# A change to a kernel

A Trainium2 kernel in raw Bass. Each change is traced through the code before it is run; then its result is given, and at the end why.

## The inputs

The reference program's inputs, by name, type and shape:

~~~text
L0_attn_Z_in: float32 [4, 256, 256]
L0_attn_A_l: float32 [32, 32]
L0_attn_r_l: float32 [1]
L0_attn_B_l: float32 [32, 32]
L0_attn_C_l: float32 [32, 32]
L0_ffn_rn_pre1: float32 [256]
L0_ffn_rn_pre2: float32 [256]
L0_ffn_rn_post1: float32 [256]
L0_ffn_rn_post2: float32 [256]
L0_ffn_rn_post: float32 [256]
L0_ffn_w_gate: float32 [256, 1024]
L0_ffn_w_up: float32 [256, 1024]
L0_ffn_w_down: float32 [1024, 256]
L0_ffn_router_w: float32 [256, 8]
L0_ffn_router_scale: float32 [256]
L0_ffn_per_expert_scale: float32 [8]
L0_ffn_we_gate: float32 [8, 256, 128]
L0_ffn_we_up: float32 [8, 256, 128]
L0_ffn_we_down: float32 [8, 128, 256]
L1_attn_w_dkv: float32 [128, 256]
L1_attn_w_q: float32 [256, 256]
L1_attn_w_uk: float32 [256, 128]
L1_attn_w_uv: float32 [256, 128]
L1_attn_w_o: float32 [256, 256]
L1_ffn_wg: float32 [256, 8]
L1_ffn_w1: float32 [8, 128, 256]
L1_ffn_w2: float32 [8, 256, 128]
~~~

## The kernel

This version passes the check below. Parts that the changes do not touch are left out, as marked.

~~~python
from collections import namedtuple
from contextlib import ExitStack
import concourse.bass as bass
from concourse import mybir
F32 = mybir.dt.float32
F32R = mybir.dt.float32r
U32 = mybir.dt.uint32
ALU = mybir.AluOpType
ACT = mybir.ActivationFunctionType
AX = mybir.AxisListType
P = 128
D = 256
# ... lines 13 to 17 left out
E = 8
# ... lines 19 to 24 left out
SA = 32
HEADS = 16
HD = D // HEADS
SLOT = 32
SEQ = 256
LAG = 2
STAGES = ["ffn0", "attn0", "ffn0", "ffn1", "attn1", "ffn1"]
WA = 2 * D + 2 * P + D + D + 2 * D
# ... lines 33 to 38 stand in the diff
N_SETUP = 6
def program(nc, x_in, w0, w1, wr, pre, posts, att0, r0, ident_in, cap_in, iota_in, wa, sel_in, bias_in, out,
            stages=STAGES):
    with ExitStack() as ctx:
        def sb(name, shape, dt=F32):
            return ctx.enter_context(nc.sbuf_tensor(name, shape, dt))
        def sem(name):
            return ctx.enter_context(nc.semaphore(name))
        ps = ctx.enter_context(nc.psum_tensor("ps", [P, 8, 512], F32))
# ... lines 48 to 61 left out
        ident = sb("ident", [P, P])
# ... lines 63 to 68 left out
        macc = sb("macc", [P, BT, D])
# ... lines 70 to 104 left out
        with ExitStack() as first:
            def sb0(name, shape, dt=F32R):
                return first.enter_context(nc.sbuf_tensor(name, shape, dt))
            w0u_h = sb0("w0u_h", [P, U0, KC, 2, P])
            w0u_l = sb0("w0u_l", [P, U0, KC, 2, P])
            w0d_h = sb0("w0d_h", [P, U0, D])
# ... lines 111 to 117 stand in the diff
        qh = sb("qh", [P, 2, BLK], F32R)
        ql = sb("ql", [P, 2, BLK], F32R)
        kh, kl = ah, al
# ... lines 121 to 136 stand in the diff
        pre_s = sem("pre_weights_loaded")
        const_s = sem("consts_loaded")
        stage_s = [sem(f"stage_loaded{i}") for i in range(NST)]
        out_s = sem("out_stored")
        setup_pool = sem("setup_pool")
# ... lines 142 to 207 left out
        v_ps = sem("v_in_psum")
        v_s = sem("v_ready")
        st_ps = sem("stack_in_psum")
        sta_s = sem("stack_by_act")
# ... lines 212 to 221 stand in the diff
        rec_s = sem("softmax_reciprocal")
        on_s = sem("out_normed")
        o2_ps = sem("out_normed_t_in_psum")
        oth_s = sem("out_hi")
        otl_s = sem("out_lo")
        y_ps = sem("attn1_out_in_psum")
        yt_s = sem("attn1_tile_added")
        block = ctx.enter_context(nc.Block())
        plan, blocks = [], {"ffn0": 0, "ffn1": 0, "attn0": 0, "attn1": 0}
        for s, kind in enumerate(stages):
            plan.append(Stage(s, kind, 2 * s, blocks[kind] * (2 if kind == "attn0" else 1),
                              stages[s - 1] if s else None, stages[s + 1] if s + 1 < len(stages) else None,
                              blocks["ffn0"], blocks["ffn1"]))
            blocks[kind] += 2
        f0, norms = blocks["ffn0"], 2 * len(stages)
        routed = {}
        for st in plan:
            if st.kind.startswith("ffn"):
                for b in range(2):
                    routed[st.kind, st.k + b] = len(routed)
        def zt_count(p):
            return sum(1 for st in plan if st.kind != "attn0" for b in range(2) if st.p + b <= p)
        def units(st, b, kind):
            return {"ffn0": U0, "ffn1": U1}[kind] * ({"ffn0": st.d0, "ffn1": st.d1}[kind] + b * (st.kind == kind))
        def before(st, b):
            return st.kind if b else st.before
        blocks_before_attn1 = [st.d1 for st in plan if st.kind == "attn1"][0] if "attn1" in stages else 0
        def prepare_at(st, b):
            return 5 if b == 0 else 4
# ... lines 251 to 266 stand in the diff
        def _(sp):
            def load_x(b):
                sp.dma_start(x[:, BT * b:BT * (b + 1), :],
                             x_in[BLK * b:BLK * (b + 1), :].rearrange("(t p) d -> p t d", p=P)).then_inc(x_in_s[b], 16)
# ... lines 271 to 278 left out
            if "attn1" in stages:
# ... lines 280 to 282 left out
                sp.dma_start(sel_raw, sel_in.rearrange("p a b c -> p (a b c)")).then_inc(sel_in_s, 16)
                sp.dma_start(bias[:, :], bias_in).then_inc(sel_in_s, 16)
# ... lines 285 to 289 left out
        @block.gpsimd
        def _(pool):
# ... lines 292 to 296 left out
            def ln_scale(p):
                if p >= norms:
                    return
                kind = stages[p // 2]
                if kind == "ffn0":
# ... lines 302 to 318 left out
            def split_squares(fb, count):
                for k, st in enumerate(st for st in plan if st.kind == "attn0"):
# ... lines 321 to 328 left out
            def hidden_lo(st, b):
                for c in range(U1):
# ... lines 331 to 335 left out
                    nc.gpsimd.tensor_tensor(al[:, slot, :], act32[:, n % 2, :], ah[:, slot, :].bitcast(F32),
                                            ALU.subtract).then_inc(al1_s, 1)
# ... lines 338 to 345 left out
                    if st.k + b == 1 and c >= U1 - WL and "attn1" in stages:
                        i = c - (U1 - WL)
                        cols = slice(i * WA // WL, (i + 1) * WA // WL)
                        if i == 0:
# ... lines 350 to 355 stand in the diff
                    if st.kind == "ffn1":
# ... lines 357 to 362 stand in the diff
                        moe_rms(st.k + b)
                        sum_rms(st.k + b)
                if st.kind == "ffn1" and st.k == 0 and "attn1" in stages:
                    pool.wait_ge(wal_s, WL)
# ... lines 367 to 372 stand in the diff
                pe.matmul(o, lh, rh, start=start, stop=False, **kw)
                pe.matmul(o, ll, rh, start=False, stop=False, **kw)
                return pe.matmul(o, lh, rl, start=False, stop=stop, **kw)
            def transposes(p):
                pe.wait_ge(z_s, p + 1)
                if p == 0:
                    pe.wait_ge(ident_s, 16)
                for kc in range(KC):
                    for t in range(BT):
                        mm = pe.transpose(ps[:, kc, t * P:(t + 1) * P], z2[:, p % 2, t, kc * P:(kc + 1) * P],
                                          ident[:, :])
                mm.then_inc(zt_s, 1)
            def logits_t(which, bank, first):
                if first:
                    pe.wait_ge(wr_split, 1)
                for kc in range(KC):
                    mm = split3(ps[:, bank, :], wr_h[:, which, kc, :], wr_l[:, which, kc, :],
                                zh[:, kc, :], zl[:, kc, :], kc == 0, kc == KC - 1)
                mm.then_inc(lgt_ps_s, 1)
            def logits(bank, n):
                pe.wait_ge(lgt_s, n + 1)
                for t in range(BT):
                    mm = pe.transpose(ps[:, bank, t * E:(t + 1) * E], lgt[:, t * P:(t + 1) * P], ident[0:E, 0:E])
                mm.then_inc(lg_ps_s, 1)
# ... lines 397 to 403 left out
            def block_start(st, b):
# ... lines 405 to 408 left out
                if before(st, b) != "attn1":
# ... lines 410 to 414 left out
            def ffn0(st):
                k = st.k
                for b in range(2):
                    for c in range(U0):
# ... lines 419 to 428 left out
                        for g in range(2):
                            for kc in range(KC):
                                mm = split3(ps[:, 2 * (n % 2) + g, :], w0u_h[:, c, kc, g, :], w0u_l[:, c, kc, g, :],
                                            zh[:, kc, :], zl[:, kc, :], kc == 0, kc == KC - 1)
                        mm.then_inc(gu_s, 1)
# ... lines 434 to 444 left out
            def down0(n):
# ... lines 446 to 458 left out
                base = 4 if c < J0 or (c - J0) % 2 else 6
                for t in range(BT):
                    o = ps[:, base + t // 2, (t % 2) * D:(t % 2 + 1) * D]
                    start = (c == 0 and t % 2 == 0) if c < J0 else True
                    mm = split3(o, ah[:, n % NA, t * P:(t + 1) * P], al[:, n % NA, t * P:(t + 1) * P],
                                w0d_h[:, c, :], w0d_l[:, c, :], start, c >= J0 - 1, skip_group_check=c < J0)
                mm.then_inc(down_s, 1)
            def ffn1(st):
                k = st.k
                for b in range(2):
                    for c in range(U1):
                        n, fb = U1 * (k + b) + c, k + b
                        last_out = before(st, b) == "attn1"
                        if c == 0:
                            block_start(st, b)
                            if last_out:
                                out_back(3, 0)
                                out_back(3, 1)
# ... lines 477 to 482 left out
                            if last_out:
                                out_turn(3, 0)
                                out_turn(3, 1)
                        if c == 1 and last_out:
                            out_project(3, 0)
                            out_project(3, 1)
# ... lines 489 to 493 left out
                        for kc in range(KC):
                            mm = split3(ps[:, n % 3, :], w1_h[:, c, kc * P:(kc + 1) * P], w1_l[:, c, kc * P:(kc + 1) * P],
                                        zh[:, kc, :], zl[:, kc, :], kc == 0, kc == KC - 1)
                        mm.then_inc(h1_s, 1)
# ... lines 498 to 501 left out
            def down1(n):
# ... lines 503 to 506 left out
                if "attn1" in stages and n == U1 * 2:
                    pe.wait_ge(yt_s, 8)
                for t in range(BT):
                    mm = split3(ps[:, 6 - 2 * (n % 2) + t // 2, (t % 2) * D:(t % 2 + 1) * D],
                                ah[:, slot, t * P:(t + 1) * P], al[:, slot, t * P:(t + 1) * P],
                                w1_h[:, c, D:], w1_l[:, c, D:], True, True)
                mm.then_inc(down1_s, 1)
            def attn1(st):
                p = st.p
                for b in range(2):
                    block_start(st, b)
                    if b:
                        out_back(1, 0)
                        out_back(1, 1)
# ... lines 521 to 523 left out
                    for m in range(2):
                        for kc in range(KC):
                            w = W_Q + kc * D + m * P
                            mm = split3(ps[:, 2 + m, :], wa_h[:, w:w + P], wa_l[:, w:w + P], zh[:, kc, :], zl[:, kc, :],
                                        kc == 0, kc == KC - 1)
                        mm.then_inc(q_ps, 1)
                        if b:
                            for t in range(2):
                                (out_project if m else out_turn)(1, t)
                    for kc in range(KC):
                        w = W_C + kc * P
                        mm = split3(ps[:, 0, :], wa_h[:, w:w + P], wa_l[:, w:w + P], zh[:, kc, :], zl[:, kc, :],
                                    kc == 0, kc == KC - 1)
                    mm.then_inc(c_ps, 1)
# ... lines 538 to 547 left out
                    for t in range(BT):
                        mm = split3(ps[:, 7 * (1 - t // 2), (t % 2) * D:(t % 2 + 1) * D], ch[:, t * P:(t + 1) * P],
                                    cl[:, t * P:(t + 1) * P], wa_h[:, W_V:W_V + D], wa_l[:, W_V:W_V + D], True, True)
                    mm.then_inc(v_ps, 1)
                    for s in range(4, HEADS):
                        stack(b, s)
                        if s == 11:
# ... lines 555 to 592 stand in the diff
                        step(3, 1)
            def stack(b, s):
                half, i = divmod(s, HEADS // 2)
                m, pair = divmod(i, 4)
                if half == 0:
# ... lines 598 to 606 left out
                if s >= 4:
                    done = (HEADS * b + s - 4) // 2 + 1
                    pe.wait_ge(std_s if s % 2 else sta_s, done)
                hi, lo = (qh, ql) if half == 0 else (kh, kl)
                pe.matmul(ps[:, 1 + s % 4, :], sel[:, 2 * half, pair, :], hi[:, m, :], start=True, stop=False)
                pe.matmul(ps[:, 1 + s % 4, :], sel[:, 2 * half + 1, pair, :], lo[:, m, :], start=False, stop=True)\
                  .then_inc(st_ps, 1)
# ... lines 614 to 644 stand in the diff
            def out_back(n, t):
                pe.wait_ge(ot_s, 4 * (n + 1))
                if n:
                    pe.wait_ge(yt_s, 2 * n + t * (1 - n % 2))
# ... lines 649 to 652 left out
                for g in range(4):
                    mm = pe.transpose(ps[:, out_bank(n, t), g * P:(g + 1) * P], ot[n % 2][:, g, t * P:(t + 1) * P],
                                      ident[:, :])
                mm.then_inc(ob_ps, 1)
            def out_turn(n, t):
                pe.wait_ge(on_s, 2 * n + t + 1)
                for kc in range(KC):
                    mm = pe.transpose(ps[:, out_bank(n, t), kc * P:(kc + 1) * P], on[:, t, kc * P:(kc + 1) * P],
                                      ident[:, :])
                mm.then_inc(o2_ps, 1)
            def out_project(n, t):
                pe.wait_ge(oth_s, 2 * n + t + 1)
                pe.wait_ge(otl_s, 2 * n + t + 1)
                for kc in range(KC):
                    w = W_O + kc * D
                    mm = split3(ps[:, out_bank(n, t), 0:D], oth[:, t, kc, :], otl[:, t, kc, :],
                                wa_h[:, w:w + D], wa_l[:, w:w + D], kc == 0, kc == KC - 1)
                mm.then_inc(y_ps, 1)
            def attn0(st):
# ... lines 672 to 674 left out
                for b in range(2):
# ... lines 676 to 692 left out
                    for i in range(2):
                        pe.wait_ge(px_s, k + 2 * b + i + 1)
                        for c in range(2):
                            mm = pe.matmul(ps[:, 4 + i, c * D:(c + 1) * D], z[0:SA, 2 * i, c * P:(c + 1) * P],
                                           pxs[:, i, :], start=True, stop=True)
                        mm.then_inc(sc_ps_s, 1)
                    if b:
                        pe.wait_ge(x_s[0], st.s + 1)
                        if st.after:
                            pe.wait_ge(mt_s, k + 4)
                            transposes(p + 2)
                    for i in range(2):
                        pe.wait_ge(mt_s, k + 2 * b + i + 1)
                        pe.wait_ge(attz_s, k + 2 * b + i + 1)
                        for dt in range(2):
                            for c in range(2):
                                mm = pe.matmul(ps[:, 6 + i, dt * D:(dt + 1) * D], mt[:, i, c, dt * P:(dt + 1) * P],
                                               att[:, i, c, :], start=c == 0, stop=c == 1)
                        mm.then_inc(o0_s, 1)
# ... lines 712 to 715 left out
            for st in plan:
                {"ffn0": ffn0, "ffn1": ffn1, "attn0": attn0, "attn1": attn1}[st.kind](st)
            last = st._replace(before=st.kind, d0=f0, d1=blocks["ffn1"])
            left_downs(last, 0)
        @block.scalar
        def _(act):
            def weights_hi(u):
                act.wait_ge(stage_s[u % NST], 16 * (u // NST + 1))
                raw = stage[:, u % NST, :]
                if u < U0:
                    if u == 0:
                        act.wait_ge(pre_s, 16)
                    for kc in range(KC):
                        nc.scalar.activation(w0u_h[:, u, kc, :, :], raw[:, kc * D:(kc + 1) * D], ACT.Copy,
                                             scale=pre_c[:, int(u >= J0), kc:kc + 1])
                    nc.scalar.activation(w0d_h[:, u, :], raw[:, 2 * D:3 * D], ACT.Copy).then_inc(w_hi, 1)
                else:
                    nc.scalar.activation(w1_h[:, u - U0, :], raw[:, 0:2 * D], ACT.Copy).then_inc(w_hi, 1)
            def z_hi(p):
                act.wait_ge(zt_s, zt_count(p))
                for kc in range(KC):
                    a = nc.scalar.activation(zh[:, kc, :], ps[:, kc, :], ACT.Copy)
                a.then_inc(zh_s, 1)
# ... lines 739 to 745 left out
            def logits_t_out(n, bank):
                act.wait_ge(lgt_ps_s, n + 1)
                nc.scalar.activation(lgt, ps[0:E, bank, :], ACT.Copy).then_inc(lgt_s, 1)
            def exps(n):
                act.wait_ge(lsh_s, n + 1)
                nc.scalar.activation(lex[:, :, :], lsh[:, :, :], ACT.Exp).then_inc(lex_s, 1)
# ... lines 752 to 756 left out
            def act_hi(n):
# ... lines 758 to 760 left out
                nc.scalar.activation(ah[:, n % NA, :], act32[:, n % 2, :], ACT.Copy).then_inc(ah_s, 1)
# ... lines 762 to 768 left out
            def ffn0(st):
                p, k = st.p, st.k
                for b in range(2):
                    for c in range(U0):
                        n, fb = U0 * (k + b) + c, k + b
                        if c == 0 and before(st, b) != "attn0":
                            left_hi(st, b)
                            z_hi(p + b)
# ... lines 777 to 796 left out
                if st.after is None:
# ... lines 798 to 800 left out
            def ffn1(st):
                p, k = st.p, st.k
                for b in range(2):
                    for c in range(U1):
                        n, fb = U1 * (k + b) + c, k + b
                        if c == 0:
                            left_hi(st, b)
                            if before(st, b) != "attn1":
                                z_hi(p + b)
                            if before(st, b) == "attn1":
                                out_hi(3, 0)
                                out_hi(3, 1)
# ... lines 813 to 820 left out
                        if c == 0 and before(st, b) == "attn1":
# ... lines 822 to 830 left out
                        if fb == 1 and c == 2 and "attn1" in stages:
                            act.wait_ge(wa_s, 16)
                            nc.scalar.activation(wa_h[:, :], wa_raw, ACT.Copy).then_inc(wah_s, 1)
                        if fb == 1 and c == 4 and "attn1" in stages:
                            act.wait_ge(sel_in_s, 32)
                            nc.scalar.activation(sel[:, :, :, :].rearrange("p a b c -> p (a b c)"), sel_raw,
                                                 ACT.Copy).then_inc(sel_s, 1)
            def attn1(st):
                p = st.p
                for b in range(2):
                    if b == 0:
                        z_hi(p)
                    for m in range(2):
                        act.wait_ge(q_ps, 2 * b + m + 1)
                        nc.scalar.activation(qh[:, m, :], ps[:, 2 + m, :], ACT.Copy, scale=-(HD ** -0.5))\
                          .then_inc(qh_s, 1)
                        if b and m == 0:
                            out_hi(1, 0)
                            out_hi(1, 1)
                    act.wait_ge(c_ps, b + 1)
                    nc.scalar.activation(ch[:, :], ps[:, 0, :], ACT.Copy).then_inc(ch_s, 1)
                    for m in range(2):
                        act.wait_ge(k_ps, 2 * b + m + 1)
                        nc.scalar.activation(kh[:, m, :], ps[:, 5 + m, :], ACT.Copy).then_inc(kh_s, 1)
                    for s in range(0, HEADS, 2):
# ... lines 856 to 893 stand in the diff
                    act.wait_ge(ob_ps, 2 * (g // 4 - 1))
                nc.scalar.activation(ot[g // 4 % 2][:, g % 4, :], ps[:, pv_bank(g), g % 2 * SEQ:(g % 2 + 1) * SEQ], ACT.Copy).then_inc(ot_s, 1)
            def out_hi(n, t):
                act.wait_ge(o2_ps, 2 * n + t + 1)
                nc.scalar.activation(oth[:, t, :, :].rearrange("p c q -> p (c q)"), ps[:, out_bank(n, t), 0:D], ACT.Copy)\
                  .then_inc(oth_s, 1)
            def attn0(st):
# ... lines 901 to 903 left out
                for b in range(2):
                    for i in range(2):
# ... lines 906 to 911 left out
                        nc.scalar.activation(mt[:, i, :, :], ps[:, i, :], ACT.Copy).then_inc(mt_s, 1)
# ... lines 913 to 920 left out
                if st.after:
                    z_hi(st.p + 2)
            act.dma_start(pre_c[:, :, :], pre).then_inc(pre_s, 16)
            act.dma_start(ident[:, :], ident_in).then_inc(ident_s, 16)
            act.dma_start(wr_raw[:, :, :, :], wr).then_inc(const_s, 16)
            act.dma_start(a0[:, :], att0).then_inc(const_s, 16)
            act.dma_start(r0c[:, :], r0.partition_broadcast(P)).then_inc(const_s, 16)
# ... lines 928 to 932 left out
            for st in plan:
                {"ffn0": ffn0, "ffn1": ffn1, "attn0": attn0, "attn1": attn1}[st.kind](st)
        @block.vector
        def _(dve):
            steps = {"tk": 0}
            step = sem("setup_dve")
            V = nc.vector
            def weights_lo(u):
                dve.wait_ge(w_hi, u + 1)
                raw = stage[:, u % NST, :]
                if u < U0:
                    for kc in range(KC):
                        V.scalar_tensor_tensor(w0u_l[:, u, kc, :, :].rearrange("p g m -> p (g m)"), raw[:, kc * D:(kc + 1) * D],
                                               pre_c[:, int(u >= J0), kc:kc + 1],
                                               w0u_h[:, u, kc, :, :].rearrange("p g m -> p (g m)").bitcast(F32),
                                               ALU.mult, ALU.subtract)
                    V.tensor_tensor(w0d_l[:, u, :], raw[:, 2 * D:3 * D], w0d_h[:, u, :].bitcast(F32),
                                    ALU.subtract).then_inc(w_lo, 1)
                else:
                    V.tensor_tensor(w1_l[:, u - U0, :], raw[:, 0:2 * D], w1_h[:, u - U0, :].bitcast(F32),
                                    ALU.subtract).then_inc(w_lo, 1)
            def router_weights():
# ... lines 955 to 957 left out
                for kc in range(KC):
                    V.tensor_scalar(wr_raw[:, 0, kc, :], wr_raw[:, 0, kc, :], pre_c[:, 2, kc:kc + 1], ROOT,
                                    ALU.mult, ALU.mult).then_inc(step, 1)
                dve.wait_ge(step, KC)
                V.tensor_copy(wr_h[:, :, :, 0:E], wr_raw[:, :, :, :]).then_inc(step, 1)
                dve.wait_ge(step, 1 + KC)
                V.tensor_tensor(wr_l[:, :, :, 0:E], wr_raw[:, :, :, :], wr_h[:, :, :, 0:E].bitcast(F32),
                                ALU.subtract).then_inc(wr_split, 1)
# ... lines 966 to 1004 left out
            def shift_logits(n, bank, top):
# ... lines 1006 to 1012 left out
                V.tensor_tensor(lsh[:, :, :], lg[:, :, :], mx[:, :, 0:1].broadcast_to([P, BT, E]),
                                ALU.subtract).then_inc(lsh_s, 1)
# ... lines 1015 to 1026 left out
            def expert_weights(n, kind, slot):
# ... lines 1028 to 1041 left out
                else:
                    V.tensor_scalar(gs1[:, :, :], gs[:, :, :], 1.0, None, ALU.add).then_inc(step, 1)
                    steps["f1"] = steps.get("f1", 0) + 1
                    dve.wait_ge(step, 1 + KC + 2 * steps["f1"] - 1)
                    V.tensor_tensor(gs1[:, :, :], gs1[:, :, :], gs[:, :, :], ALU.subtract).then_inc(step, 1)
                    dve.wait_ge(step, 1 + KC + 2 * steps["f1"])
# ... lines 1048 to 1173 left out
            def ffn1(st):
                p, k = st.p, st.k
                for b in range(2):
                    for c in range(U1):
                        n, fb = U1 * (k + b) + c, k + b
                        after_ffn0, after_attn1 = (before(st, b) == kind for kind in ("ffn0", "attn1"))
                        if c == 0:
# ... lines 1181 to 1185 left out
                            if after_attn1:
                                out_lo(3, 0)
                                out_lo(3, 1)
# ... lines 1189 to 1192 left out
                        if c == 1 and after_attn1:
                            out_add(st.p - 2, 3, 0)
                            out_add(st.p - 2, 3, 1)
# ... lines 1196 to 1206 left out
                if st.after is None:
                    for i in (3, 2, 1):
                        acc1(U1 * (k + 2) - i)
            def stage_of(fb):
                return [st.s for st in plan if st.kind == "ffn1" and st.k == fb // 2 * 2][0]
            def acc1(n, later=False):
# ... lines 1213 to 1218 left out
                if e == 0 and fb == 2 and "attn1" in stages:
# ... lines 1220 to 1228 left out
            def attn1(st):
                p = st.p
                for b in range(2):
                    left_acc(st, b, 3)
                    z_lo(p + b)
                    if b:
                        out_norm(1, 0)
                        out_norm(1, 1)
                    for m in range(2):
                        dve.wait_ge(qh_s, 2 * b + m + 1)
                        V.scalar_tensor_tensor(ql[:, m, :], ps[:, 2 + m, :], -(HD ** -0.5), qh[:, m, :].bitcast(F32),
                                               ALU.mult, ALU.subtract).then_inc(ql_s, 1)
                        if b:
                            for t in range(2):
                                if m:
                                    out_add(p, 1, t)
                                else:
                                    out_lo(1, t)
# ... lines 1247 to 1249 left out
                    V.tensor_tensor(cl[:, :], ps[:, 0, :], ch[:, :].bitcast(F32), ALU.subtract).then_inc(cl_s, 1)
# ... lines 1251 to 1254 left out
                    for m in range(2):
                        dve.wait_ge(kh_s, 2 * b + m + 1)
                        V.tensor_tensor(kl[:, m, :], ps[:, 5 + m, :], kh[:, m, :].bitcast(F32), ALU.subtract)\
# ... lines 1258 to 1261 left out
                        v = ps[:, 7 * (1 - t // 2), (t % 2) * D:(t % 2 + 1) * D].rearrange("p (h d) -> p h d", d=HD)
                        i = V.tensor_copy(va[:, t, :, 0:HD], v)
                    i.then_inc(v_s, 1)
                    for s in range(5, HEADS, 2):
# ... lines 1266 to 1290 stand in the diff
                    for t in range(2):
                        out_lo(3, t)
                    for t in range(2):
                        out_add(p, 3, t)
            def stack_out(b, s):
                dve.wait_ge(st_ps, HEADS * b + s + 1)
                V.tensor_copy((qs if s < HEADS // 2 else ks)[:, s % (HEADS // 2), :], ps[:, 1 + s % 4, :])\
# ... lines 1298 to 1317 stand in the diff
                if c > 2:
                    dve.wait_ge(o2_ps, c - 2)
                o = ps[:, out_bank(n, t), :].rearrange("p (h s) -> p h s", s=SLOT)
                V.reciprocal(rec[:, t, :], o[:, :, HD]).then_inc(rec_s, 1)
                dve.wait_ge(rec_s, c)
                V.tensor_tensor(on[:, t, :].rearrange("p (h d) -> p h d", d=HD), o[:, :, 0:HD],
                                rec[:, t, :].rearrange("p (h o) -> p h o", o=1).broadcast_to([P, HEADS, HD]),
                                ALU.mult).then_inc(on_s, 1)
            def out_lo(n, t):
                dve.wait_ge(oth_s, 2 * n + t + 1)
                V.tensor_tensor(otl[:, t, :, :].rearrange("p c q -> p (c q)"), ps[:, out_bank(n, t), 0:D],
                                oth[:, t, :, :].rearrange("p c q -> p (c q)").bitcast(F32), ALU.subtract)\
                 .then_inc(otl_s, 1)
            def out_add(p, n, t):
                c = 2 * n + t + 1
                dve.wait_ge(y_ps, c)
                xt = x[:, 2 * n + t, :]
                V.tensor_tensor(xt, xt, ps[:, out_bank(n, t), 0:D], ALU.add).then_inc(yt_s, 1)
                if t == 1 and n % 2:
                    dve.wait_ge(yt_s, c)
                    V.memset(mark[:, :], 0.0).then_inc(x_s[n // 2], 1)
# ... lines 1339 to 1348 left out
            def attn0_setup():
                dve.wait_ge(const_s, 16 * N_SETUP)
                for t in range(2):
                    i = V.tensor_scalar(m0[:, t, :], ident[:, :], r0c[:, 0:1], None, ALU.mult)
# ... lines 1353 to 1357 left out
            def attn0(st):
# ... lines 1359 to 1362 left out
                last_squares(1, macc, (acc_s, E * st.d0))
                for b in range(2):
# ... lines 1365 to 1387 left out
                    elif st.after:
# ... lines 1389 to 1402 left out
            for st in plan:
                if st.kind == "ffn0" and st.k == 0:
                    weights_lo(0)
                {"ffn0": ffn0, "ffn1": ffn1, "attn0": attn0, "attn1": attn1}[st.kind](st)
def kernel(**inputs):
    import numpy as np
    import concourse.bacc as bacc
    from concourse.bass_utils import run_bass_kernel_spmd
    a = {k: np.asarray(v) for k, v in inputs.items()}
    f = {k[7:]: v for k, v in a.items() if k.startswith("L0_ffn_")}
    dense = [f[n].reshape(KC, P, J0, P) for n in ("w_gate", "w_up")]
    dense = np.stack(dense).transpose(3, 2, 1, 0, 4)
    moe = [f[n].reshape(E, KC, P, P) for n in ("we_gate", "we_up")]
    moe = np.stack(moe).transpose(1, 3, 2, 0, 4)
    down = np.concatenate([f["w_down"].reshape(J0, P, D), f["we_down"]])
    w0 = np.concatenate([np.concatenate([dense, moe]).reshape(U0, P, 2 * D), down], axis=2)
    w1u = a["L1_ffn_w1"].reshape(E, P, KC, P).transpose(0, 3, 2, 1).reshape(E, P, D)
    w1 = np.concatenate([w1u, a["L1_ffn_w2"].transpose(0, 2, 1)], axis=2)
    wr = np.stack([f["router_w"].reshape(KC, P, E), a["L1_ffn_wg"].reshape(KC, P, E)]).transpose(2, 0, 1, 3)
    pre = np.stack([f[n].reshape(KC, P) for n in ("rn_pre1", "rn_pre2", "router_scale")]).transpose(2, 0, 1)
    posts = np.concatenate([f["rn_post1"], f["rn_post2"], f["rn_post"], f["per_expert_scale"]])
    att0 = np.concatenate([a["L0_attn_A_l"].T, a["L0_attn_B_l"], a["L0_attn_C_l"]], axis=1)
    cap = np.full((P, 1), 3.4028235e38, np.float32)
    cap[P - 1] = 0.0
# ... lines 1427 to 1441 stand in the diff
        "att0": att0, "r0": a["L0_attn_r_l"], "ident": np.eye(P, dtype=np.float32), "cap": cap,
        "iota": np.tile(np.arange(E, dtype=np.float32), BT), "wa": wa, "sel": sel, "bias": bias,
    }
    arrays = {k: np.ascontiguousarray(v) for k, v in arrays.items()}
    nc = bacc.Bacc("TRN2", target_bir_lowering=False, num_devices=1)
    args = [nc.dram_tensor(f"in_{k}_dram", v.shape, mybir.dt.from_np(v.dtype), kind="ExternalInput").ap()
            for k, v in arrays.items()]
    out = nc.dram_tensor("out_dram", (TOKENS, D), F32, kind="ExternalOutput").ap()
    program(nc, *args, out)
    got = run_bass_kernel_spmd(nc, [{f"in_{k}_dram": v for k, v in arrays.items()}], core_ids=[0])
    return got.results[0]["out_dram"].reshape(4, SEQ, D)
~~~

## The check

Each version is built for the chip and then run in the instruction-level simulator with its race detector on. The run must end, and the outputs must be finite and agree with the reference within bounds. A version can fail by a data race, a semaphore race, a deadlock, NaN or inf, wrong values, a read of memory that it has not written, or a refusal by the build. The simulator fills memory that was never written with NaN and refuses most reads of bytes that still belong to an earlier tile.

## Change 1, to the kernel above

~~~diff
--- before.py
+++ after.py
@@ -33,6 +33,11 @@
 W_Q, W_C, W_K, W_V, W_O = 0, 2 * D, 3 * D, 4 * D, 5 * D
 ROWS = 3 * HD
 STEP = 64
+GROUP = 4
+ONE_ROW, LATE_ROW = 2 * GROUP, 32
+TURN = 6
+SUM = 12
+OUT_STEPS = (27, 29, 32, 34, 36, 38)
 Stage = namedtuple("Stage", "s kind p k before after d0 d1")
 FAR = 3.0e38
 NA = 3
@@ -111,7 +116,7 @@
             w0d_l = sb0("w0d_l", [P, U0, D])
         wa_h = sb("wa_h", [P, WA], F32R)
         wa_l = sb("wa_l", [P, WA], F32R)
-        sel = sb("sel", [P, 4, 4, P], F32R)
+        sel = sb("sel", [P, 5, 4, P], F32R)
         bias = sb("bias", [P, 3 * P])
         ch = sb("ch", [P, BLK], F32R)
         cl = sb("cl", [P, BLK], F32R)
@@ -121,16 +126,17 @@
         qs = sb("qs", [P, HEADS // 2, BLK], F32R)
         ks = sb("ks", [P, HEADS // 2, BLK], F32R)
         va = sb("va", [P, BT, HEADS, SLOT])
-        pb = sb("pb", [P, 4, 3 * P])
         pbt = sb("pbt", [P, 2, 4, 3 * P])
+        shift = macc[:, :, :].rearrange("p t d -> p (t d)").rearrange("p (s c m) -> p s c m", s=2, c=4)
+        shift_t = sb("shift_t", [P, 2, 3 * P], F32R)
         wa_raw = va[:, :, :, :].rearrange("p t h s -> p (t h s)")[:, 0:WA]
-        sel_raw = pbt[:, :, :, :].rearrange("p g j q -> p (g j q)")[:, 0:16 * P]
+        sel_raw = pbt[:, :, :, :].rearrange("p g j q -> p (g j q)")[:, 0:20 * P]
         ot = [b[:, :, :].rearrange("p s (g q) -> p (s g) q", q=SEQ) for b in (gel, act32)]
         on = comb[:, 0:2, :]
         oth = sb("oth", [P, 2, KC, P], F32R)
         otl = sb("otl", [P, 2, KC, P], F32R)
         mark = sb("mark", [P, 1])
-        nmin = sb("nmin", [P, 4, 2])
+        nmin = sb("nmin", [P, 2, 2, 4])
         rec = sb("rec", [P, 2, HEADS])
         x_in_s = [sem(f"x_loaded{b}") for b in range(2)]
         ident_s = sem("ident_loaded")
@@ -212,10 +218,14 @@
         std_s = sem("stack_by_dve")
         s_ps = sem("scores_in_psum")
         sm_s = sem("scores_biased")
+        shz_s = sem("shift_constants")
+        shh_s = sem("shift_hi")
+        shl_s = sem("shift_lo")
+        sht_ps = sem("shift_t_in_psum")
+        sht_s = sem("shift_t_ready")
+        t_ps = sem("scores_t_in_psum")
         exp_s = sem("probs_ready")
-        t_ps = sem("probs_t_in_psum")
-        ptd_s = sem("probs_t_by_dve")
-        pta_s = sem("probs_t_by_act")
+        cap_s = sem("probs_masked")
         pv_ps = sem("pv_in_psum")
         ot_s = sem("out_t_ready")
         ob_ps = sem("out_back_in_psum")
@@ -251,16 +261,12 @@
         last_ffn0 = max(st.s for st in plan if st.kind == "ffn0")
         WL = 4
         TK = 11
-        by_act = (1, 3)
-        def copied(hd):
-            mine = [j for j in range(4) if (j in by_act) == (hd % 4 in by_act)]
-            return pta_s if hd % 4 in by_act else ptd_s, len(mine) * (hd // 4) + mine.index(hd % 4) + 1
         def pv_bank(g):
-            return 2 if g % 8 == 7 else 5
+            return 6 if g % 8 == 7 else 5
         def score_bank(hd):
-            return hd % (2 * HEADS) % 3
-        def turn_bank(hd):
-            return (3, 4, 6)[hd % 3]
+            return hd % 2
+        def turned_bank(hd):
+            return 3 + hd % 2
         def out_bank(n, t):
             return 5 if t and n % 2 else 7
         @block.sync
@@ -350,6 +356,11 @@
                             pool.wait_ge(wah_s, 1)
                         nc.gpsimd.tensor_tensor(wa_l[:, cols], wa_raw[:, cols], wa_h[:, cols].bitcast(F32),
                                                 ALU.subtract).then_inc(wal_s, 1)
+            def mask(hd):
+                pool.wait_ge(exp_s, hd + 1)
+                both = pbt[:, hd // 4 % 2, hd % 4, 0:2 * P].rearrange("p (c q) -> p c q", c=2)
+                nc.gpsimd.affine_select(both, both, pattern=[[0, 2], [1, P]], compare_op=ALU.is_ge, fill=0.0, base=0,
+                                        channel_multiplier=-1).then_inc(cap_s, 1)
             ln_scale(0)
             for st in plan:
                 for b in range(2):
@@ -357,6 +368,9 @@
                         hidden_lo(st, b)
                     else:
                         ln_scale(st.p + b + 1)
+                    if st.kind == "attn1":
+                        for hd in range(2 * HEADS * b, 2 * HEADS * (b + 1)):
+                            mask(hd)
                     if st.kind == "ffn0":
                         rms(0, dsq_s, rd_s, st.k + b, 1.0 / D, RMS_EPS)
                     if st.kind == "ffn0" and not (b and st.after == "ffn1"):
@@ -367,6 +381,13 @@
                     nc.gpsimd.memset(va[:, :, :, :], 0.0).then_inc(wal_s, 1)
                     pool.wait_ge(wal_s, WL + 1)
                     nc.gpsimd.memset(va[:, :, :, HD:HD + 1], 1.0).then_inc(wal_s, 1)
+                    nc.gpsimd.memset(shift[:, :, :, :], 0.0).then_inc(shz_s, 1)
+                    pool.wait_ge(shz_s, 1)
+                    for r in range(2):
+                        c = STEP * r
+                        nc.gpsimd.memset(shift[:, :, :, c + ONE_ROW:c + ONE_ROW + 1], 1.0)
+                        i = nc.gpsimd.memset(shift[:, :, 3, c + LATE_ROW:c + LATE_ROW + 1], 1.0)
+                    i.then_inc(shz_s, 1)
         @block.tensor
         def _(pe):
             def split3(o, lh, ll, rh, rl, start, stop, **kw):
@@ -555,38 +576,32 @@
                             pe.wait_ge(sta_s, 8 * b + 5)
                             pe.wait_ge(v_s, b + 1)
                             scores(2 * HEADS * b)
-                    for hb in range(2 * HEADS):
+                    for hb in range(2 * HEADS + SUM):
                         hd = 2 * HEADS * b + hb
-                        if hb == 0:
-                            continue
-                        if hb < HEADS:
+                        if 0 < hb < HEADS:
                             s = HEADS // 2 + hb // 2
                             pe.wait_ge(std_s if s % 2 else sta_s, 8 * b + s // 2 + 1)
-                        if hb < 3:
-                            pe.wait_ge((sta_s, std_s)[hb - 1], 8 * b + 7)
-                        scores(hd)
+                        if hb == 1:
+                            pe.wait_ge(sta_s, 8 * b + 7)
+                        if 0 < hb < 2 * HEADS:
+                            scores(hd)
                         if hb == 2:
                             pe.wait_ge(sta_s, 8 * (b + 1))
                             pe.wait_ge(std_s, 8 * (b + 1))
                             pe.wait_ge(v_s, b + 1)
-                        if hb >= 3:
-                            probs_turn(hd - 3)
-                        if hb % 4 in (1, 2) and hb >= 8:
-                            pv(hd // 4 - 2, hb % 4 - 1)
-                        for i, (at, step) in enumerate(zip((7, 9, 12, 14), 2 * (out_back, out_turn, out_project))):
-                            if hb == HEADS + at:
-                                step(2 * b, i // 3)
-                    probs_turn(2 * HEADS * (b + 1) - 3)
-                    out_turn(2 * b, 1)
-                    probs_turn(2 * HEADS * (b + 1) - 2)
-                    for c in range(2):
-                        pv(8 * (b + 1) - 2, c)
-                    probs_turn(2 * HEADS * (b + 1) - 1)
-                    if b == 0 or st.after:
-                        transposes(p + b + 1)
-                    out_project(2 * b, 1)
-                    for c in range(2):
-                        pv(8 * (b + 1) - 1, c)
+                        if hb % GROUP == 1 and GROUP < hb < 2 * HEADS + GROUP:
+                            shift_turn(hd // GROUP - 1)
+                        if TURN <= hb < 2 * HEADS + TURN:
+                            scores_t(hd - TURN)
+                        if hb % GROUP == 0 and hb >= SUM:
+                            for c in range(2):
+                                pv((hd - SUM) // GROUP, c)
+                        if hb in OUT_STEPS:
+                            i = OUT_STEPS.index(hb)
+                            (out_back, out_turn, out_project)[i % 3](2 * b, i // 3)
+                        if hb == 2 * HEADS + 1 and (b == 0 or st.after):
+                            pe.wait_ge(sm_s, 2 * HEADS * (b + 1))
+                            transposes(p + b + 1)
                 if st.after != "ffn1":
                     for step in (out_back, out_turn, out_project):
                         step(3, 0)
@@ -614,31 +629,45 @@
             def scores(hd):
                 t0, h = (hd // HEADS % 2) * SEQ, hd % HEADS
                 r0, r1 = STEP * (h % 2), STEP * (h % 2) + ROWS
-                if hd >= 3:
-                    pe.wait_ge(exp_s, hd - 2)
+                if hd >= 2:
+                    pe.wait_ge(sm_s, hd - 1)
                 pe.matmul(ps[:, score_bank(hd), 0:P], qs[r0:r1, h // 2, t0:t0 + P], ks[r0:r1, h // 2, t0:t0 + P],
                           start=True, stop=True)
                 pe.matmul(ps[:, score_bank(hd), P:3 * P], qs[r0:r1, h // 2, t0 + P:t0 + 2 * P],
                           ks[r0:r1, h // 2, t0:t0 + 2 * P], start=True, stop=True).then_inc(s_ps, 1)
-            def probs_turn(hd):
-                pe.wait_ge(exp_s, hd + 1)
-                if hd >= 3:
-                    pe.wait_ge(*copied(hd - 3))
-                for c in range(3):
-                    mm = pe.transpose(ps[:, turn_bank(hd), c * P:(c + 1) * P], pb[:, hd % 4, c * P:(c + 1) * P],
-                                      ident[:, :])
-                mm.then_inc(t_ps, 1)
+            def shift_turn(g):
+                if g == 0:
+                    pe.wait_ge(shz_s, 2)
+                pe.wait_ge(shl_s, g + 1)
+                if g:
+                    pe.wait_ge(sht_s, g)
+                for i, block in enumerate((3, 0, 2)):
+                    mm = pe.transpose(ps[:, 2, i * P:(i + 1) * P], shift[:, g % 2, block, :], ident[:, :])
+                mm.then_inc(sht_ps, 1)
+            def scores_t(hd):
+                t0, h = (hd // HEADS % 2) * SEQ, hd % HEADS
+                r0, r1 = STEP * (h % 2), STEP * (h % 2) + ROWS
+                bank = turned_bank(hd)
+                pe.wait_ge(sht_s, hd // GROUP + 1)
+                if hd >= 2:
+                    pe.wait_ge(exp_s, hd - 1)
+                pe.matmul(ps[:, bank, 0:3 * P], sel[r0:r0 + LATE_ROW + 1, 4, hd % GROUP, :],
+                          shift_t[r0:r0 + LATE_ROW + 1, hd // GROUP % 2, :], start=True, stop=False,
+                          skip_group_check=True)
+                pe.matmul(ps[:, bank, 0:P], ks[r0:r1, h // 2, t0 + P:t0 + 2 * P], qs[r0:r1, h // 2, t0 + P:t0 + 2 * P],
+                          start=False, stop=False, skip_group_check=True)
+                pe.matmul(ps[:, bank, P:3 * P], ks[r0:r1, h // 2, t0:t0 + P], qs[r0:r1, h // 2, t0:t0 + 2 * P],
+                          start=False, stop=True, skip_group_check=True).then_inc(t_ps, 1)
             def pv(g, c):
                 n, gi = divmod(g, 4)
                 if c == 0:
-                    for j in (2, 3):
-                        pe.wait_ge(*copied(4 * g + j))
+                    pe.wait_ge(cap_s, GROUP * (g + 1))
                     if g and pv_bank(g) == 5:
                         pe.wait_ge(ot_s, g)
                 for j in range(4):
                     o = ps[SLOT * j:SLOT * (j + 1), pv_bank(g), g % 2 * SEQ + c * P:(g % 2 + 1) * SEQ]
                     mm = pe.matmul(o, va[:, 2 * (n % 2) + c, 4 * gi + j, :],
-                                   pbt[:, g % 2, j, c * SEQ:SEQ + c * P], start=c == 0, stop=c == 1,
+                                   pbt[:, g % 2, j, P * (1 - c):P * (3 - 2 * c)], start=c == 0, stop=c == 1,
                                    skip_group_check=True, tile_position=(0, SLOT * j))
                 if c == 1:
                     mm.then_inc(pv_ps, 1)
@@ -856,38 +885,34 @@
                         act.wait_ge(st_ps, HEADS * b + s + 1)
                         dst = (qs if s < HEADS // 2 else ks)[:, s % (HEADS // 2), :]
                         nc.scalar.activation(dst, ps[:, 1 + s % 4, :], ACT.Copy).then_inc(sta_s, 1)
-                    for hb in range(2 * HEADS):
+                    for hb in range(2 * HEADS + SUM):
                         hd = 2 * HEADS * b + hb
-                        if hb >= 4 and hd % 4 in by_act:
-                            probs_t(hd - 4)
-                        if hb == HEADS + 10:
+                        if hb % GROUP == 1 and GROUP < hb < 2 * HEADS + GROUP:
+                            shift_out(hd // GROUP - 1)
+                        if TURN <= hb < 2 * HEADS + TURN:
+                            probs(hd - TURN)
+                        if hb % GROUP == 1 and hb > SUM:
+                            out_t((hd - SUM) // GROUP)
+                        if hb == OUT_STEPS[1] + 1:
                             out_hi(2 * b, 0)
-                        act.wait_ge(sm_s, hd + 1)
-                        if hd >= 4:
-                            act.wait_ge(t_ps, hd - 3)
-                        nc.scalar.activation(pb[:, hd % 4, 0:P], ps[:, score_bank(hd), 0:P], ACT.Exp,
-                                             bias=nmin[:, hd % 4, 0:1], scale=-1.0)
-                        nc.scalar.activation(pb[:, hd % 4, P:3 * P], ps[:, score_bank(hd), P:3 * P], ACT.Exp,
-                                             bias=nmin[:, hd % 4, 1:2], scale=-1.0).then_inc(exp_s, 1)
-                        if hb % 4 == 2 and hb >= 8:
-                            out_t(hd // 4 - 2)
-                    for i in (4, 3, 2, 1):
-                        if (4 - i) in by_act:
-                            probs_t(2 * HEADS * (b + 1) - i)
-                    out_hi(2 * b, 1)
-                    if b == 0 or st.after:
-                        z_hi(p + b + 1)
-                    out_t(8 * (b + 1) - 2)
-                    out_t(8 * (b + 1) - 1)
+                        if hb == 2 * HEADS + 2 and (b == 0 or st.after):
+                            z_hi(p + b + 1)
+                        if hb == OUT_STEPS[4] + 1:
+                            out_hi(2 * b, 1)
                 if st.after != "ffn1":
                     out_hi(3, 0)
                     out_hi(3, 1)
-            def probs_t(hd):
+            def shift_out(g):
+                act.wait_ge(sht_ps, g + 1)
+                if g >= 2:
+                    act.wait_ge(t_ps, GROUP * (g - 1))
+                nc.scalar.activation(shift_t[:, g % 2, :], ps[:, 2, 0:3 * P], ACT.Copy).then_inc(sht_s, 1)
+            def probs(hd):
                 act.wait_ge(t_ps, hd + 1)
                 if hd >= 8:
-                    act.wait_ge(pv_ps, hd // 4 - 1)
-                nc.scalar.activation(pbt[:, hd // 4 % 2, hd % 4, :], ps[:, turn_bank(hd), 0:3 * P], ACT.Copy)\
-                  .then_inc(pta_s, 1)
+                    act.wait_ge(pv_ps, hd // GROUP - 1)
+                nc.scalar.activation(pbt[:, hd // GROUP % 2, hd % GROUP, :], ps[:, turned_bank(hd), 0:3 * P], ACT.Exp,
+                                     scale=-1.0).then_inc(exp_s, 1)
             def out_t(g):
                 act.wait_ge(pv_ps, g + 1)
                 if g >= 8:
@@ -1266,25 +1291,27 @@
                         if s == 13:
                             bias_min(2 * HEADS * b)
                         stack_out(b, s)
-                    for hb in range(2 * HEADS):
+                    for hb in range(2 * HEADS + SUM):
                         hd = 2 * HEADS * b + hb
-                        if hb in (HEADS + 8, HEADS + 15):
-                            out_norm(2 * b, hb // (HEADS + 15))
-                        if hb == HEADS + 11:
-                            out_lo(2 * b, 0)
-                        if hb == HEADS + 13:
-                            out_add(p, 2 * b, 0)
-                        if hb:
+                        if 0 < hb < 2 * HEADS:
                             bias_min(hd)
-                        if hb >= 4 and hd % 4 not in by_act:
-                            probs_t(hd - 4)
+                        if hb % GROUP == GROUP - 1 and hb < 2 * HEADS:
+                            shift_hi(hd // GROUP)
+                            shift_lo(hd // GROUP)
                         if hb == 6 or hb == 10:
                             prepare(p + b + 1, hb // 8)
-                    for i in (4, 3, 2, 1):
-                        if (4 - i) not in by_act:
-                            probs_t(2 * HEADS * (b + 1) - i)
-                    out_lo(2 * b, 1)
-                    out_add(p, 2 * b, 1)
+                        if hb == OUT_STEPS[0] + 1:
+                            out_norm(2 * b, 0)
+                        if hb == OUT_STEPS[1] + 2:
+                            out_lo(2 * b, 0)
+                        if hb == OUT_STEPS[2] + 1:
+                            out_add(p, 2 * b, 0)
+                        if hb == OUT_STEPS[3] + 1:
+                            out_norm(2 * b, 1)
+                        if hb == OUT_STEPS[4] + 2:
+                            out_lo(2 * b, 1)
+                        if hb == OUT_STEPS[5] + 1:
+                            out_add(p, 2 * b, 1)
                 if st.after != "ffn1":
                     for t in range(2):
                         out_norm(3, t)
@@ -1298,20 +1325,29 @@
                  .then_inc(std_s, 1)
             def bias_min(hd):
                 dve.wait_ge(s_ps, hd + 1)
-                if hd >= 4:
-                    dve.wait_ge(exp_s, hd - 3)
                 if hd == 0:
                     dve.wait_ge(sel_in_s, 32)
                 for c, (lo, hi) in enumerate(((0, P), (P, 3 * P))):
                     s = ps[:, score_bank(hd), lo:hi]
                     i = V.tensor_tensor_reduce(s, s, bias[:, lo:hi], 1.0, FAR, ALU.add, ALU.min,
-                                               nmin[:, hd % 4, c:c + 1])
+                                               nmin[:, hd // GROUP % 2, c, hd % GROUP:hd % GROUP + 1])
                 i.then_inc(sm_s, 1)
-            def probs_t(hd):
-                dve.wait_ge(t_ps, hd + 1)
-                if hd >= 8:
-                    dve.wait_ge(pv_ps, hd // 4 - 1)
-                V.tensor_copy(pbt[:, hd // 4 % 2, hd % 4, :], ps[:, turn_bank(hd), 0:3 * P]).then_inc(ptd_s, 1)
+            def shifts(g):
+                m = nmin[:, g % 2, :, :].rearrange("p c (o j) -> p c o j", o=1).broadcast_to([P, 2, 4, GROUP])
+                cols = shift[:, g % 2, :, :].rearrange("p (c r) (k m) -> p c (r k) m", c=2, k=2)
+                return m, cols[:, :, :, 0:GROUP], cols[:, :, :, GROUP:2 * GROUP]
+            def shift_hi(g):
+                m, hi, lo = shifts(g)
+                dve.wait_ge(sm_s, GROUP * (g + 1))
+                if g == 0:
+                    dve.wait_ge(shz_s, 2)
+                if g >= 2:
+                    dve.wait_ge(sht_ps, g - 1)
+                V.tensor_copy(hi.bitcast(F32R), m).then_inc(shh_s, 1)
+            def shift_lo(g):
+                m, hi, lo = shifts(g)
+                dve.wait_ge(shh_s, g + 1)
+                V.tensor_tensor(lo, m, hi, ALU.subtract).then_inc(shl_s, 1)
             def out_norm(n, t):
                 c = 2 * n + t + 1
                 dve.wait_ge(ob_ps, c)
@@ -1427,15 +1463,20 @@
     t = {n: a["L1_attn_" + n].T for n in ("w_q", "w_dkv", "w_uk", "w_uv", "w_o")}
     chunks = {n: v.reshape(-1, P, v.shape[1]).transpose(1, 0, 2).reshape(P, -1) for n, v in t.items()}
     wa = np.concatenate([chunks[n] for n in ("w_q", "w_dkv", "w_uk", "w_uv", "w_o")], axis=1)
-    sel = np.zeros((P, 4, 4, P), np.float32)
+    sel = np.zeros((P, 5, 4, P), np.float32)
     for pair in range(4):
         for e in range(2):
             for r in range(HD):
                 for part, kinds in enumerate(((0, 2), (1, 2), (0, 3))):
                     for kind in kinds:
                         sel[(2 * pair + e) * HD + r, kind, pair, STEP * e + HD * part + r] = 1.0
+    for r in (0, STEP):
+        for j in range(GROUP):
+            sel[r + j, 4, j, :] = sel[r + GROUP + j, 4, j, :] = -1.0
+            sel[r + ONE_ROW, 4, j, :] = -0.0625 * np.arange(P)
+            sel[r + LATE_ROW, 4, j, :] = -0.0625 * P
     q, j = np.arange(SEQ)[:, None], np.arange(SEQ)[None, :]
-    far = np.where(j <= q, 0.0625 * (q - j), FAR).astype(np.float32)
+    far = np.where(j <= q, -0.0625 * j, FAR).astype(np.float32)
     bias = np.concatenate([far[:P, :P], far[P:, :]], axis=1)
     arrays = {
         "x": a["L0_attn_Z_in"].reshape(TOKENS, D), "w0": w0, "w1": w1, "wr": wr, "pre": pre, "posts": posts,
~~~

### Trace

1. Hunks in order.
 - Constants GROUP=4, ONE_ROW=8, LATE_ROW=32, TURN=6, SUM=12 and OUT_STEPS.
 - `sel` grows to [P,5,4,P]; `pb` goes; `shift` is a view of `macc`; `shift_t` is new; `sel_raw` widens; `nmin` becomes [P,2,2,4].
 - Semaphores shz, shh, shl, sht_ps, sht and cap arrive; ptd and pta go.
 - Banks: scores 0/1, shift turn 2, turned scores 3/4, pv 5 with 6 for g%8==7.
 - Pool gains `mask` and the shift memsets.
 - PE gains `shift_turn` and `scores_t`, and the `pv` slices change.
 - ACT: exp now writes `pbt`; `shift_out` is new.
 - DVE: `bias_min` loses its exp_s wait; `shift_hi` and `shift_lo` are new.
 - Host: `sel` plane 4, and bias -0.0625*j.

2. Space and shapes. `pb` frees 4*384*4 = 6144 B. `sel` adds 2048, `shift_t` 3072 and `nmin` 32, so the total shrinks by 992 B. `macc` has 4*256 = 1024 floats and `shift` 2*4*128 = 1024. `sel_raw` needs 2560 of pbt's 3072 floats. All fit.

3. Is the algebra the same softmax? q is scaled by -(HD^-0.5), so PSUM holds -score. The old bias 0.0625(q-j) becomes -0.0625j, which differs by a constant per query. The minimum m therefore moves by the same constant, and exp(-(s-m)) is unchanged. `scores_t` adds, through sel plane 4, -1*(hi+lo) = -m and -0.0625*key from row 8. The late block (keys 128..255) also gets -0.0625*128 from row 32. Signs agree.

4. Do the columns agree? `shift_turn` uses blocks (3,0,2). Block 3 is c=1 with the late row, block 0 is c=0, and block 2 is c=1. `scores_t` puts late keys x second queries in 0:P, and first keys x all queries in P:3P. These match. `pv` with c=0 takes P:3P (256 columns) and c=1 takes 0:P (128 columns) into the second half of the output. Both match. Rows 9..31 of `shift_t` are zero from the memset, and so are those of sel, so no stale NaN enters.

5. Mask. `affine_select` with pattern [[0,2],[1,P]] and multiplier -1 keeps q-p >= 0 in columns 0:2P, which are exactly the two diagonal blocks. Block 2P:3P needs no mask. Before the mask, future keys can exceed the row maximum, with at most about 8 extra from the position term. fp32 exp overflows only near 88, which is unlikely for normalised inputs. Pool touches SBUF only, which is legal.

6. `shift_hi` views: `cols` is [P,2,4,64] with steps 256, 64, 1. `hi` is columns 0:4 and `lo` 4:8. `m` broadcasts over the four copies. That is three free dimensions in each operand, the size that the Trainium skill's Vector scalar-operand page gives for tensor_tensor patterns. `hi` is rounded by writing through F32R, and `shift_t` is written as F32R by ACT before the matmul reads it. `shift` and `ident` are both F32 for the transpose.

7. Scores hand-off. `scores(hd)` waits sm_s hd-1, so hd=2 waits for `bias_min(0)`, the last reader of bank 0. Exp no longer reads these banks. hd=1 enters bank 1 after sta_s 8b+7, which covers stack s=12. hb=2 waits for every stack copy, so banks 2, 3 and 4 are free before hb=5 and hb=6.

8. Does `nmin` suffer from the dropped exp_s wait? Its readers are now only DVE. `bias_min(8)` rewrites slot 0; it waits s_ps 9, and `scores(8)` follows `shift_turn(0)` at hb=5, which waited shl_s 1. So `shift_lo(0)` has finished. The read side is `shift_hi`, waiting sm_s 4(g+1), and `shift_lo`, waiting shh_s. Closed.

9. Shift slots. `shift_hi(2)` waits sht_ps 1, so turn 0 is done with slot 0. `shift_turn(g)` waits sht_s g before rewriting bank 2. `shift_out(2)` waits t_ps 4, so heads 0..3 are done with shift_t slot 0. `scores_t(hd)` waits exp_s hd-1, the reader of its bank two heads earlier.

10. Could row tiles collide in one bank? Heads alternate start partitions 0 and 64. `score_bank` and `turned_bank` follow hd%2, so each bank sees one row tile. The sel matmul of 33 rows starts at the same r0 as the 48-row ones. Its start=True covers all 384 columns, and both later matmuls accumulate on written bits. The PSUM page's row-tile warning is met.

11. `pbt` and pv. `probs(8)` waits pv_ps 1 and `pv(g)` waits cap_s 4(g+1); `mask` waits exp_s, so the unmasked third block is ordered through Pool too. Bank 5 is rewritten only after ot_s g. g=7 uses bank 6, whose k values were read out into `kh` and `kl`, for which the stacks waited (kh_s, kl_s). In b=1, `out_back(1,0)` waits ot_s 8 before later work reuses banks 5 and 6.

12. Deadlock, first trips: PE hb=5 turn 0 needs DVE hb=3; ACT hb=5 copies; PE hb=6 makes head 0; ACT hb=9 makes head 3; PE hb=12 runs `pv(0)`, needing mask 3. Pool masks follow `ln_scale(p+b+1)`, which presumably needs `prepare` at DVE hb 6. DVE hb=10 needs s_ps 11 and no pv. ACT hb=13 runs `out_t(0)`; hb=14 `probs(8)` needs pv_ps 1, which is available.

13. Middle and last trips. `out_back(0,0)` at PE 27 needs ot_s 4, from ACT 25. DVE 28 norms, PE 29 turns, ACT 30 hi, DVE 31 lo, PE 32 projects, DVE 33 adds. The second goes PE 34, DVE 35, PE 36, ACT 37, DVE 38, PE 38, DVE 39. At PE 38 the wait on otl_s is met by DVE 38, which needs only ACT 37. The last pv is hb=40 and the last out_t hb=41, inside range 44. `transposes` at hb=33 waits sm_s 32(b+1), met by DVE 31. `z_hi` at ACT 34 follows. No cycle.

14. Second block. q writes banks 2 and 3. sht_s 8 was waited by `scores_t(28)` onward, and cap_s 32 by pv(7) implies all exps are done. `qs`, `ks` and `va` are overwritten only after PE increments that come behind the old reads.

15. `macc` as `shift`: Pool clears it after both blocks of the first ffn1, whose hidden work depends on normalised x built from the last ffn0 sums. shz_s 1 orders zeros before ones, and DVE and PE wait shz_s 2; the increment sits on the last ones-memset, and each Pool core runs in order on its own partitions. Whether `acc1` uses `macc` lies in lines left out. The printed use, `last_squares(1, macc, ...)`, belongs to attn0.

16. For `out_back(0,1)` on bank 7 the printed wait is under `if n`; the n=0 case sits in lines left out, and the order add-then-back is kept from before (DVE 33, PE 34).

17. Weighing. No printed line leads to a fault. The riskiest new access is the Pool memset of `shift` over `macc`; its first use is closed by `pe.wait_ge(shz_s, 2)` and `dve.wait_ge(shz_s, 2)`, while its order after the old sums rests on the chain through z. Second is the unmasked exp, bounded by normalised inputs. The forecast is a pass.

Verdict before the run: it passes the check (chance of passing: 83 in 100).

### Result

The version passed the check. It also gave the right result on a Trainium2 chip.

## Why change 1 passed

A near version failed with a data race:

~~~text
PsumBankConflict: PSUM bank conflict (core 0): Activation READ(ps) and the earlier PE WRITE(ps) both use PSUM bank 6, partitions 0-31, and nothing orders them: the earlier instruction is PE instruction #2338 and engine Activation is only synchronized with PE instructions through #2333.
Prior Instruction I-3402 :  PE Matmult out=[dt.float32@ps_set+3456:[[4096, 32], [1, 128]]] in=[dt.float32@pbt_set+1536:[[3072, 128], [1, 128]], dt.float32@va_set+1920:[[2048, 128], [1, 32]]] start_tensor_calc=False stop_tensor_calc=True tile_size=(128, 32) tile_position=(0, 0) 
[cut]
~~~

From that version to this one:

~~~diff
--- before.py
+++ after.py
@@ -603,6 +603,4 @@
                             pe.wait_ge(sm_s, 2 * HEADS * (b + 1))
                             transposes(p + b + 1)
-                    for c in range(2):
-                        pv(8 * (b + 1) - 1, c)
                 if st.after != "ffn1":
                     for step in (out_back, out_turn, out_project):
@@ -902,5 +900,4 @@
                         if hb == OUT_STEPS[4] + 1:
                             out_hi(2 * b, 1)
-                    out_t(8 * (b + 1) - 1)
                 if st.after != "ffn1":
                     out_hi(3, 0)
~~~

The easiest place to break is the tail of the rewritten pipeline. Both loops now run `range(2 * HEADS + SUM)`, 44 trips. `if hb % GROUP == 0 and hb >= SUM` issues `pv` at hb = 12, 16, ..., 40, which is groups 0 to 7 once each. `out_t` follows at 13, ..., 41. Group 7 uses bank 6, and `if g and pv_bank(g) == 5` gives bank 6 no wait on `ot_s`. Its safety therefore rests on a single `pv` run into it in each block, which `out_t(7)` waits for with `act.wait_ge(pv_ps, g + 1)`.

The near version kept `pv(8 * (b + 1) - 1, c)` and `out_t(8 * (b + 1) - 1)` after the loops, so group 7 ran twice. The printed write fits it: 3456 = 6*512 + 256 + 128, an odd group with c = 1; 1920 in `va` gives n odd, gi = 3, j = 0. If #2333 is the first run's last matmul, #2338 is the duplicate's fifth, its first with c = 1. A read by `out_t(7)` that waits only for `pv_ps` 8 is unordered with it; which of the two `out_t` calls read is not printed.

The message gives the rule: PE and Activation on one bank, same partitions, need an order. The PSUM page of the Trainium skill agrees. The near version on a chip: not run.

The trace in hindsight. Step 13 decided it: "The last pv is hb=40 and the last out_t hb=41, inside range 44", so the loop alone serves group 7. Step 11 named bank 6 for that group.

Step 11's "Bank 5 is rewritten only after ot_s g" holds for `pv`, which it describes; the wait is skipped at g = 0, when no earlier group has used the bank. The k projection and `out_back(1, 1)` also write bank 5; in the second block they come behind the wait for `ot_s` 8 that the step names next.

Steps 12 ("presumably"), 15 and 16 rested on left-out lines. In step 16, "DVE 33, PE 34" is program position on two engines, not an order. The pass settles in the simulator that the `macc` clear and the first `out_back` are ordered; the chip run separately gave the right result.

To carry over. When a software-pipelined loop is lengthened to cover its drain, count which groups the loop already issues and check that no leftover tail call repeats one, above all for a PSUM bank whose rewrite carries no wait on its reader.
